# Moving the low half of the V split from VectorE to GpSimd, with a reordered VectorE and GpSimd pipeline step

A Trainium2 kernel in raw Bass, reviewed for correctness before it was run.

## The reference

~~~python
import numpy as np
import jax
import jax.numpy as jnp
def _softmax(x, axis=-1):
    return jax.nn.softmax(x, axis=axis)
def _gelu(x):
    return jax.nn.gelu(x, approximate=True)
def _silu(x):
    return jax.nn.silu(x)
def _sigmoid(x):
    return jax.nn.sigmoid(x)
def _layernorm(x, axis=-1, eps=1e-5):
    m = jnp.mean(x, axis=axis, keepdims=True)
    v = jnp.var(x, axis=axis, keepdims=True)
    return (x - m) / jnp.sqrt(v + eps)
def _scatter_add(tgt, idx, src, axis=0):
    return tgt.at[idx].add(src)
def _segment_sum(src, seg, n):
    return jax.ops.segment_sum(src, seg, n)
kernel_name = 'mk_conv_preact_d1_conv_nhwc128_6d1b78'
def setup_inputs(seed: int = 0):
    np.random.seed(seed)
    _w = jnp.asarray
    def _rec_inputs():
        import jax
        import jax.numpy as jnp
        _gk = jax.random.key(seed)
        x = -0.000125 + 0.9999 * jax.random.normal(jax.random.fold_in(_gk, 1), (16, 64, 256, 128), jnp.float32)
        return x
    x = _rec_inputs()
    def _L0_conv_setup():
        import jax, jax.numpy as jnp
        import numpy as np
        NUM_HEAD = 2
        key = jax.random.key(seed)
        k1, k2, k3 = jax.random.split(key, 3)
        B, G, L, C = (16, 64, 256, 128)
        x = jax.random.normal(k1, (B, G, L, C), dtype=jnp.float32)
        W_qkv = jax.random.normal(k2, (3 * C, C), dtype=jnp.float32) * C ** (-0.5)
        b_qkv = jax.random.normal(k3, (3 * C,), dtype=jnp.float32) * 0.02
        return {'x': x, 'W_qkv': W_qkv, 'b_qkv': b_qkv}
    _L0_conv_all = _L0_conv_setup()
    _L0_conv_in = {k: v for k, v in _L0_conv_all.items() if k in ('W_qkv', 'b_qkv', )}
    del _L0_conv_all
    return {
        "x": x,
        "L0_conv_W_qkv": _L0_conv_in["W_qkv"],
        "L0_conv_b_qkv": _L0_conv_in["b_qkv"],
    }
def reference(x, L0_conv_W_qkv, L0_conv_b_qkv):
    import jax
    import jax.numpy as jnp
    def _L0_conv_ref(x, W_qkv, b_qkv):
        import jax, jax.numpy as jnp
        import numpy as np
        NUM_HEAD = 2
        B, G, L, C = x.shape
        H = NUM_HEAD
        c = C // H
        scale = C ** 0.5
        qkv = jnp.einsum('bglc,dc->bgld', x, W_qkv) + b_qkv
        qkv = qkv.reshape(B, G, L, 3, H, c).transpose(3, 0, 1, 4, 2, 5)
        q, k, v = (qkv[0], qkv[1], qkv[2])
        score = jnp.einsum('bghlc,bghmc->bghlm', q, k) / scale
        score = jax.nn.softmax(score, axis=-1)
        out = jnp.einsum('bghlm,bghmc->bghlc', score, v)
        out = out.transpose(0, 1, 3, 2, 4).reshape(B, G, L, C)
        return out
    def _gn(v, G=32, eps=1e-5):
        B_, H_, W_, C_ = v.shape
        g = v.reshape(B_, H_, W_, G, C_ // G)
        m = jnp.mean(g, axis=(1, 2, 4), keepdims=True)
        s = jnp.var(g, axis=(1, 2, 4), keepdims=True)
        return ((g - m) / jnp.sqrt(s + eps)).reshape(v.shape)
    def _ln_c(v, eps=1e-6):
        m = jnp.mean(v, axis=-1, keepdims=True)
        s = jnp.var(v, axis=-1, keepdims=True)
        return (v - m) / jnp.sqrt(s + eps)
    def _ln_t(v, eps=1e-5):
        m = jnp.mean(v, axis=-1, keepdims=True)
        s = jnp.var(v, axis=-1, keepdims=True)
        return (v - m) / jnp.sqrt(s + eps)
    def _to_tokens(v):
        B_, H_, W_, C_ = v.shape
        return v.reshape(B_, H_ * W_, C_)
    def _from_tokens(t, like):
        return t.reshape(like.shape)
    x = x + _L0_conv_ref(_gn(x), L0_conv_W_qkv, L0_conv_b_qkv)
    return x
_drawn_inputs = setup_inputs
def setup_inputs(seed=0):
    import zlib
    import numpy as np
    out = dict(_drawn_inputs(seed))
    spreads = {}
    factors = {}
    for name, (base, spread) in spreads.items():
        noise = np.random.default_rng([zlib.crc32(name.encode()), seed]).standard_normal(out[name].shape)
        drawn = base * np.exp(spread * noise) if base else spread * noise
        out[name] = jnp.asarray(drawn.astype(out[name].dtype))
    for name, factor in factors.items():
        out[name] = (out[name] * factor).astype(out[name].dtype)
    return out
~~~

## The kernel before

This version passed the check below.

~~~python
import math
from contextlib import ExitStack
import concourse.bass as bass
from concourse import mybir
F32 = mybir.dt.float32
F32R = mybir.dt.float32r
F16 = mybir.dt.float16
I32 = mybir.dt.int32
ALU = mybir.AluOpType
ACT = mybir.ActivationFunctionType
AX = mybir.AxisListType
P = 128
UNROLL = 4
P_SCALE = 2.0 ** 15
V_TOP = 2.0 ** 14
EPS = 1e-5
def groupnorm_attention(nc: bass.Bass, x: bass.AP, w: bass.AP, b: bass.AP, out: bass.AP):
    IMAGES, ROWS, TOK, C = x.shape
    HEADS, GROUPS = 2, 32
    HC = C // HEADS
    GC = C // GROUPS
    J = TOK // P
    BLOCKS = IMAGES * ROWS
    LAST = BLOCKS - 1
    SCALE = 1.0 / math.sqrt(C)
    NORM_COUNT = ROWS * TOK * GC
    HALF_COUNT = ROWS * J * GC // 2
    assert C == P and J == 2 and ROWS * J * GC == 512 and BLOCKS % UNROLL == 0
    FINISH = 12
    STATS_FROM = ROWS - FINISH - GROUPS
    assert STATS_FROM % UNROLL == 0 and FINISH % UNROLL == 0
    X_AHEAD = 2
    MEASURE = "measure"
    LOADS = 4
    LB = ROWS // LOADS
    SETTLE = UNROLL
    LAG = STATS_FROM
    CHUNKS = ROWS // UNROLL
    QK, PAIR = HEADS * J * TOK, HEADS * J * J
    x_img = x.rearrange("n r (p j) c -> n p r (j c)", j=J)
    out_rows = out.rearrange("n r (p j) c -> (n r) p (j c)", j=J)
    with ExitStack() as ctx:
        def sb(name, shape, dt=F32):
            return ctx.enter_context(nc.sbuf_tensor(name, shape, dt))
        def bank(name):
            return ctx.enter_context(nc.psum_tensor(name, [P, 512], F32))
        def sem(name):
            return ctx.enter_context(nc.semaphore(name))
        image = sb("image", [P, 2, ROWS, J * C])
        x_ring = sb("x_ring", [P, 4, J * C])
        y_ring = sb("y_ring", [P, 4, J * C])
        xc = sb("xc", [P, 4, TOK])
        qk = sb("qk", [P, 2, 2, TOK])
        prob = sb("prob", [P, 2, QK])
        p_hi = sb("p_hi", [P, 2, QK], F16)
        p_lo = sb("p_lo", [P, 2, QK], F16)
        pt_hi = sb("pt_hi", [P, 4, PAIR, P], F16)
        pt_lo = sb("pt_lo", [P, 4, PAIR, P], F16)
        v_hi = sb("v_hi", [P, 4, J, HEADS, HC + 1], F16)
        v_lo = sb("v_lo", [P, 4, J, HEADS, HC + 1], F16)
        neg_max = sb("neg_max", [P, 2, HEADS, J])
        rsum = sb("rsum", [P, 2, J * HEADS])
        o_norm = sb("o_norm", [P, 2, J * HEADS, HC])
        ident = sb("ident", [P, P])
        w_in = sb("w_in", [P, 3, C])
        b_in = sb("b_in", [P, 3])
        w_t = sb("w_t", [P, 3, C])
        w_norm = sb("w_norm", [P, 2, 3, C])
        bound = sb("bound", [P, 3])
        v_scale = sb("v_scale", [P, 4])
        spread = sb("spread", [P, 2, P])
        vb_row = sb("vb_row", [P, C])
        vb_hi = sb("vb_hi", [P, C], F16)
        vb_split = sb("vb_split", [P, C], F16)
        half_ones = sb("half_ones", [P, P], F16)
        bn = sb("bn", [P, GROUPS, 2, 3])
        first_bn = sb("first_bn", [P, GROUPS, 2 * LOADS, 3])
        first_dev = sb("first_dev", [P, GROUPS, 2 * LOADS])
        st = sb("st", [P, 6, GROUPS])
        dev = sb("dev", [P, GROUPS, 2])
        wide = sb("wide", [P, 2, GROUPS, GC])
        norm = sb("norm", [P, 2, 2])
        mean_of = sb("mean_of", [P, P])
        var_of = sb("var_of", [P, P])
        xt_bank = bank("xt_bank")
        qk_bank = bank("qk_bank")
        v_bank = bank("v_bank")
        s_bank = [[bank(f"s_bank{m}{h}") for h in range(HEADS)] for m in range(2)]
        o_bank = bank("o_bank")
        o_view = o_bank[:, 0:J * HEADS * (HC + 1)].rearrange("p (a c) -> p a c", c=HC + 1)
        first_in = [sem(f"first_in{i}") for i in range(LOADS)]
        loaded = [sem(f"loaded{i}") for i in range(2)]
        ring_in = sem("ring_in")
        stored = [sem(f"stored{i}") for i in range(2)]
        hi_in = [sem(f"hi_in{i}") for i in range(2)]
        lo_in = [sem(f"lo_in{i}") for i in range(2)]
        xt_done = sem("xt_done")
        xc_done = sem("xc_done")
        qk_done = sem("qk_done")
        qkc_done = sem("qkc_done")
        v_done = sem("v_done")
        vhi_done = sem("vhi_done")
        vlo_done = sem("vlo_done")
        s_done = sem("s_done")
        max_done = [sem(f"max_done{h}") for h in range(HEADS)]
        exp_done = sem("exp_done")
        phi_done = sem("phi_done")
        plo_done = sem("plo_done")
        pv_done = sem("pv_done")
        rsum_done = sem("rsum_done")
        o_done = sem("o_done")
        y_done = sem("y_done")
        bn_done = sem("bn_done")
        stat_step = sem("stat_step")
        stat_mm = sem("stat_mm")
        w_loaded = sem("w_loaded")
        const_done = sem("const_done")
        setup_dve = sem("setup_dve")
        setup_pe = sem("setup_pe")
        waited = sem("waited")
        STAT_STEPS = 23
        MEANS_READY, SQUARES_READY, RSTD_READY = 1, 7, 21
        STAT_AT = J * HEADS * (HC + 1)
        STAT_MM_AT = (0, 2, 6)
        STAT_OPS_AT = {0: ((1,),), 1: ((2,), (3,), (4,), (5,)), 2: ((6,), (7,)), 3: ((8, 9), (10,), (11,), (12,)),
                       4: ((13,), (14,), (15,), (16,)), 5: ((17,), (18,), (19,), (20,)), 6: ((21,),),
                       7: ((22,), (23,))}
        block = ctx.enter_context(nc.Block())
        def known_below(base, n):
            return isinstance(base, int) and base < n
        def landed(base, v):
            return base * 8 + 16 * (v // 2 + 1)
        def wait_apart(eng, what, count):
            eng.wait_ge(what, count).then_inc(waited, 1)
        def schedule(eng, order, share=None, bring=None):
            def step(base, first_row, u, par, row=None, what=None, coming=None):
                def run(lead, stage, *head):
                    v = u + lead
                    if isinstance(base, int) and not 0 <= base + v <= LAST:
                        return
                    if row is None:
                        at = (par, first_row + v)
                    else:
                        at = (par if 0 <= row + lead < ROWS else 1 - par, (row + lead) % ROWS)
                    stage(*head, base, v, at)
                def next_image(place):
                    if what is not None and (place == MEASURE) == (what[0] == MEASURE):
                        share(base, u, par, what, place)
                if coming is not None and u == 0 and bring is not None:
                    bring(base, *coming)
                order(run, next_image)
            def run_image(img, par, first, last):
                final = isinstance(img, int) and img + 2 >= IMAGES
                g = img * ROWS
                start = SETTLE
                if first:
                    start = 2 * UNROLL
                    for i in range(-2 * UNROLL, start):
                        if bring is not None and i >= 0:
                            for c in range(i, CHUNKS - LAG // UNROLL, start):
                                bring(None, 1, 1, c * UNROLL)
                        step(i // UNROLL * UNROLL, i // UNROLL * UNROLL, i % UNROLL, par, None, None,
                             (1, 1, ROWS - LAG + i) if i >= 0 else None)
                else:
                    for i in range(SETTLE):
                        step(g + i // UNROLL * UNROLL, 0, i % UNROLL, par, i, None,
                             None if last else (img + 1, 1 - par, ROWS - LAG + i))
                with eng.Fori(0, (STATS_FROM - start) // UNROLL) as t:
                    for u in range(UNROLL):
                        step(t * UNROLL + g + start, t * UNROLL + start, u, par, None, None,
                             None if last else (img + 1, 1 - par, t * UNROLL + (ROWS - LAG + start), first))
                with eng.Fori(0, GROUPS // UNROLL) as t:
                    for u in range(UNROLL):
                        step(t * UNROLL + g + STATS_FROM, t * UNROLL + STATS_FROM, u, par, None,
                             None if last else (MEASURE, img + 1, t * UNROLL + u),
                             None if final else (img + 2, par, t * UNROLL + (STATS_FROM - LAG)))
                for i in range(FINISH):
                    row = ROWS - FINISH + i
                    step(g + row // UNROLL * UNROLL, 0, row % UNROLL, par, row,
                         None if last else ("finish", img + 1, i), None if final else (img + 2, par, row - LAG))
                if last:
                    for i in range(2 * UNROLL):
                        step(g + ROWS + i // UNROLL * UNROLL, 0, i % UNROLL, par, ROWS + i)
            run_image(0, 0, True, False)
            with eng.Fori(0, IMAGES // 2 - 2) as q:
                for s in range(2):
                    run_image(q * 2 + (1 + s), 1 - s, False, False)
            for img in range(IMAGES - 3, IMAGES):
                run_image(img, img % 2, False, img == IMAGES - 1)
        @block.sync
        def _(sp):
            def transpose_high(base, v, at):
                if not known_below(base, 4 - v):
                    wait_apart(sp, pv_done, base + (v - 3))
                wait_apart(sp, phi_done, base + (v + 1))
                sp.dma_start_transpose(pt_hi[:, v % 4, :, :], p_hi[:, v % 2, :]).then_inc(hi_in[v % 2], 16)
            def transpose_low(base, v, at):
                wait_apart(sp, plo_done, base + (v + 1))
                sp.dma_start_transpose(pt_lo[:, v % 4, :, :], p_lo[:, v % 2, :]).then_inc(lo_in[v % 2], 16)
            def store(base, v, at):
                if v % 2:
                    return
                k = v % 4 // 2
                sp.wait_ge(y_done, base + (v + 2))
                sp.dma_start(out_rows[bass.ds(base + v, 2)].rearrange("r p c -> p r c"),
                             y_ring[:, 2 * k:2 * k + 2, :]).then_inc(stored[k], 16)
            sp.dma_start(w_in[:, :, :], w.rearrange("(t d) c -> d t c", d=P)).then_inc(w_loaded, 16)
            for t in range(3):
                sp.dma_start(b_in[:, t:t + 1], b[t * P:(t + 1) * P].rearrange("(d a) -> d a", a=1)).then_inc(w_loaded, 16)
            for part in range(LOADS):
                sp.dma_start(image[:, 0, part * LB:(part + 1) * LB, :],
                             x_img[0, :, part * LB:(part + 1) * LB, :]).then_inc(first_in[part], 16)
            def order(run, next_image):
                run(-2, transpose_low)
                run(-6, store)
                run(-1, transpose_high)
            schedule(sp, order)
            for k in range(2):
                sp.wait_ge(stored[k], 16 * BLOCKS // 4)
        @block.tensor
        def _(pe):
            def x_transpose(base, v, at):
                m = v % 4
                pe.wait_ge(ring_in, base + (v + 1))
                if not known_below(base, 1 - v):
                    pe.wait_ge(xc_done, base + v)
                for j in range(J):
                    mm = pe.transpose(xt_bank[:, j * P:(j + 1) * P], x_ring[:, m, j * C:(j + 1) * C], ident[:, :])
                mm.then_inc(xt_done, 1)
            def project_qk(base, v, at):
                pe.wait_ge(xc_done, base + (v + 1))
                if not known_below(base, 1 - v):
                    pe.wait_ge(qkc_done, base + v)
                for t in range(2):
                    mm = pe.matmul(qk_bank[:, t * TOK:(t + 1) * TOK], w_norm[:, at[0], t, :], xc[:, v % 4, :],
                                   start=True, stop=True)
                mm.then_inc(qk_done, 1)
            def project_v(base, v, at):
                if not known_below(base, 1 - v):
                    pe.wait_ge(vlo_done, base + v)
                pe.matmul(v_bank[:, 0:J * C], half_ones[:, :], vb_split[:, :].unsqueeze(1).broadcast_to([P, J, C]),
                          start=True, stop=False)
                for j in range(J):
                    mm = pe.matmul(v_bank[:, j * C:(j + 1) * C], xc[:, v % 4, j * P:(j + 1) * P],
                                   w_norm[:, at[0], 2, :], start=False, stop=(j == J - 1))
                mm.then_inc(v_done, 1)
            def scores(base, v, at):
                pe.wait_ge(qkc_done, base + (v + 1))
                if not known_below(base, 2 - v):
                    pe.wait_ge(exp_done, base + (v - 1))
                m = v % 2
                for a in range(J):
                    for h in range(HEADS):
                        c = slice(h * HC, (h + 1) * HC)
                        mm = pe.matmul(s_bank[m][h][:, a * TOK:(a + 1) * TOK], qk[c, m, 0, a * P:(a + 1) * P],
                                       qk[c, m, 1, :], start=True, stop=True)
                mm.then_inc(s_done, 1)
            def values(base, v, at):
                pe.wait_ge(hi_in[v % 2], landed(base, v))
                pe.wait_ge(lo_in[v % 2], landed(base, v))
                pe.wait_ge(vlo_done, base + (v + 1))
                if not known_below(base, 1 - v):
                    pe.wait_ge(o_done, base + v)
                m = v % 4
                for h in range(HEADS):
                    for a in range(J):
                        for j in range(J):
                            i = (h * J + a) * J + j
                            for n, (pp, vv) in enumerate(((pt_lo, v_hi), (pt_hi, v_lo), (pt_hi, v_hi))):
                                mm = pe.matmul(o_view[:, a * HEADS + h, :], pp[:, m, i, :], vv[:, m, j, h, :],
                                               start=(j == 0 and n == 0), stop=(j == J - 1 and n == 2))
                mm.then_inc(pv_done, 1)
            def statistics(n, part):
                if part == 0:
                    pe.wait_ge(stat_step, n + MEANS_READY)
                    pe.matmul(o_bank[:, STAT_AT:STAT_AT + GROUPS], mean_of[:, :], st[:, 0, :],
                              start=True, stop=True).then_inc(stat_mm, 1)
                elif part == 1:
                    pe.wait_ge(stat_step, n + SQUARES_READY)
                    pe.matmul(o_bank[:, STAT_AT:STAT_AT + GROUPS], var_of[:, :], st[:, 3, :], start=True, stop=True)
                    pe.transpose(o_bank[:, STAT_AT + GROUPS:STAT_AT + GROUPS + P],
                                 wide[:, 0, :, :].rearrange("p g c -> p (g c)"), ident[:, :]).then_inc(stat_mm, 1)
                else:
                    pe.wait_ge(stat_step, n + RSTD_READY)
                    pe.transpose(o_bank[:, STAT_AT:STAT_AT + P],
                                 wide[:, 1, :, :].rearrange("p g c -> p (g c)"), ident[:, :]).then_inc(stat_mm, 1)
            pe.wait_ge(const_done, 13)
            pe.wait_ge(setup_dve, 5)
            for t in range(3):
                pe.transpose(s_bank[0][0][:, t * P:(t + 1) * P], w_in[:, t, :], ident[:, :])
            for i in range(2):
                mm = pe.transpose(s_bank[0][1][:, i * P:(i + 1) * P], spread[:, i, :], ident[:, :])
            mm.then_inc(setup_pe, 1)
            for part in range(3):
                statistics(0, part)
            pe.wait_ge(stat_step, STAT_STEPS)
            def share(base, u, par, what, place):
                if what[0] == "finish" and what[2] in STAT_MM_AT:
                    pe.wait_ge(o_done, base + (u - 3))
                    statistics(what[1] * STAT_STEPS, STAT_MM_AT.index(what[2]))
            def order(run, next_image):
                run(0, scores)
                run(+1, project_qk)
                run(0, project_v)
                next_image(0)
                run(-3, values)
                run(+3, x_transpose)
            schedule(pe, order, share)
        @block.scalar
        def _(act):
            def x_copy(base, v, at):
                act.wait_ge(xt_done, base + (v + 1))
                if not known_below(base, 4 - v):
                    act.wait_ge(v_done, base + (v - 3))
                act.activation(xc[:, v % 4, :], xt_bank[:, 0:TOK], ACT.Identity,
                               bias=norm[:, at[0], 0:1]).then_inc(xc_done, 1)
            def qk_copy(base, v, at):
                act.wait_ge(qk_done, base + (v + 1))
                if not known_below(base, 2 - v):
                    act.wait_ge(s_done, base + (v - 1))
                for t in range(2):
                    ins = act.activation(qk[:, v % 2, t, :], qk_bank[:, t * TOK:(t + 1) * TOK], ACT.Identity,
                                         bias=b_in[:, t:t + 1])
                ins.then_inc(qkc_done, 1)
            def v_high(base, v, at):
                act.wait_ge(v_done, base + (v + 1))
                if not known_below(base, 4 - v):
                    act.wait_ge(pv_done, base + (v - 3))
                act.activation(v_hi[:, v % 4, :, :, 0:HC],
                               v_bank[:, 0:J * C].rearrange("p (j h c) -> p j h c", j=J, h=HEADS),
                               ACT.Copy).then_inc(vhi_done, 1)
            def exponent(h, base, v, at):
                m = v % 2
                act.wait_ge(max_done[h], base + (v + 1))
                if h == 0 and not known_below(base, 2 - v):
                    act.wait_ge(plo_done, base + (v - 1))
                for a in range(J):
                    c = (h * J + a) * TOK
                    ins = act.activation(prob[:, m, c:c + TOK], s_bank[m][h][:, a * TOK:(a + 1) * TOK], ACT.Exp,
                                         bias=neg_max[:, m, h, a:a + 1])
                if h == HEADS - 1:
                    ins.then_inc(exp_done, 1)
            act.wait_ge(setup_dve, 16)
            def share(base, u, par, what, place):
                if what[0] == "finish" and what[2] == FINISH - X_AHEAD:
                    act.wait_ge(stat_step, (what[1] + 1) * STAT_STEPS)
            def order(run, next_image):
                next_image(0)
                run(-1, exponent, 0)
                run(-1, exponent, 1)
                run(+2, x_copy)
                run(+1, qk_copy)
                run(0, v_high)
            def bring(base, img, par, row, free=False):
                if not (free or base is None or known_below(base, LAG)):
                    act.wait_ge(y_done, base - (LAG - UNROLL))
                rows = bass.ds(row, UNROLL)
                act.dma_start(image[:, par, rows, :], x_img[img, :, rows, :]).then_inc(loaded[par], 16)
            schedule(act, order, share, bring)
        @block.vector
        def _(dve):
            def row_max(h, base, v, at):
                m = v % 2
                dve.wait_ge(s_done, base + (v + 1))
                if not known_below(base, 2 - v):
                    dve.wait_ge(exp_done, base + (v - 1))
                dve.tensor_reduce(neg_max[:, m, h, :], s_bank[m][h][:, :].rearrange("p (a k) -> p a k", a=J),
                                  AX.X, ALU.max, negate=True).then_inc(max_done[h], 1)
            def p_low(base, v, at):
                dve.wait_ge(phi_done, base + (v + 1))
                if not known_below(base, 2 - v):
                    dve.wait_ge(lo_in[v % 2], landed(base, v - 2))
                dve.scalar_tensor_tensor(out=p_lo[:, v % 2, :], in0=prob[:, v % 2, :], scalar=P_SCALE,
                                         in1=p_hi[:, v % 2, :], op0=ALU.mult,
                                         op1=ALU.subtract).then_inc(plo_done, 1)
            def v_low(base, v, at):
                dve.wait_ge(vhi_done, base + (v + 1))
                dve.tensor_tensor(v_lo[:, v % 4, :, :, 0:HC],
                                  v_bank[:, 0:J * C].rearrange("p (j h c) -> p j h c", j=J, h=HEADS),
                                  v_hi[:, v % 4, :, :, 0:HC], ALU.subtract).then_inc(vlo_done, 1)
            def sums(base, v, at):
                dve.wait_ge(pv_done, base + (v + 1))
                dve.reciprocal(rsum[:, v % 2, :], o_view[:, :, HC]).then_inc(rsum_done, 1)
            def divide(base, v, at):
                m = v % 2
                dve.wait_ge(rsum_done, base + (v + 1))
                if not known_below(base, 2 - v):
                    dve.wait_ge(y_done, base + (v - 1))
                dve.scalar_tensor_tensor(out=o_norm[:, m, :, :], in0=o_view[:, :, 0:HC], scalar=v_scale[:, 2:3],
                                         in1=rsum[:, m, :].unsqueeze(2).broadcast_to([P, J * HEADS, HC]),
                                         op0=ALU.mult, op1=ALU.mult).then_inc(o_done, 1)
            def measure(group, par):
                dve.bn_stats(bn[:, bass.ds(group, 1), :, :].rearrange("p g a b -> p (g a b)"),
                             image[:, par, :, :].rearrange("p r (j c) -> p (r j) c", j=J)[:, :, bass.ds(group * GC, GC)]
                             ).then_inc(bn_done, 1)
            def measure_first(part, group):
                ins = dve.bn_stats(first_bn[:, group, 2 * part:2 * part + 2, :].rearrange("p a b -> p (a b)"),
                                   image[:, 0, part * LB:(part + 1) * LB, :].rearrange(
                                       "p r (j c) -> p (r j) c", j=J)[:, :, group * GC:(group + 1) * GC])
                if part == LOADS - 1:
                    ins.then_inc(bn_done, 1)
            def statistics(n, images, par, k, parts, bn, dev):
                if k > 1:
                    dve.wait_ge(stat_step, n + (k - 1))
                if k == 1:
                    dve.wait_ge(bn_done, (images + 1) * GROUPS)
                    ins = dve.tensor_reduce(st[:, 0, :], bn[:, :, :, 1], AX.X, ALU.add)
                elif k == 2:
                    dve.wait_ge(stat_mm, images * 3 + 1)
                    ins = dve.tensor_scalar(st[:, 1, :], o_bank[:, STAT_AT:STAT_AT + GROUPS], 2.0 / parts, None, ALU.mult)
                elif k == 3:
                    ins = dve.tensor_tensor(dev[:, :, :], bn[:, :, :, 1],
                                            st[:, 1, :].unsqueeze(2).broadcast_to([P, GROUPS, parts]), ALU.subtract)
                elif k == 4:
                    ins = dve.tensor_tensor(dev[:, :, :], dev[:, :, :], dev[:, :, :], ALU.mult)
                elif k == 5:
                    ins = dve.scalar_tensor_tensor(out=dev[:, :, :], in0=dev[:, :, :], scalar=HALF_COUNT * 2.0 / parts,
                                                   in1=bn[:, :, :, 2], op0=ALU.mult, op1=ALU.add)
                elif k == 6:
                    ins = dve.tensor_reduce(st[:, 3, :], dev[:, :, :], AX.X, ALU.add)
                elif k == 7:
                    ins = dve.tensor_scalar(wide[:, 0, :, :], st[:, 1, :].unsqueeze(2).broadcast_to([P, GROUPS, GC]),
                                            -1.0, None, ALU.mult)
                elif k == 8:
                    dve.wait_ge(stat_mm, images * 3 + 2)
                    ins = dve.tensor_scalar(st[:, 4, :], o_bank[:, STAT_AT:STAT_AT + GROUPS], EPS, None, ALU.add)
                elif k == 9:
                    ins = dve.tensor_copy(norm[:, par, 0:1], o_bank[:, STAT_AT + GROUPS:STAT_AT + GROUPS + 1])
                elif k == 10:
                    ins = dve.tensor_scalar(st[:, 2, :].bitcast(I32), st[:, 4, :].bitcast(I32), 1, None,
                                            ALU.logical_shift_right)
                elif k == 11:
                    ins = dve.tensor_scalar(st[:, 5, :].bitcast(I32), st[:, 2, :].bitcast(I32), -1.0,
                                            float(0x5F3759DF), ALU.mult, ALU.add)
                elif k in (12, 15, 18):
                    ins = dve.tensor_tensor(st[:, 2, :], st[:, 5, :], st[:, 5, :], ALU.mult)
                elif k in (13, 16, 19):
                    ins = dve.scalar_tensor_tensor(out=st[:, 2, :], in0=st[:, 2, :], scalar=-0.5,
                                                   in1=st[:, 4, :], op0=ALU.mult, op1=ALU.mult)
                elif k in (14, 17, 20):
                    ins = dve.scalar_tensor_tensor(out=st[:, 5, :], in0=st[:, 2, :], scalar=1.5,
                                                   in1=st[:, 5, :], op0=ALU.add, op1=ALU.mult)
                elif k == 21:
                    ins = dve.tensor_copy(wide[:, 1, :, :], st[:, 5, :].unsqueeze(2).broadcast_to([P, GROUPS, GC]))
                elif k == 22:
                    dve.wait_ge(stat_mm, images * 3 + 3)
                    ins = dve.tensor_copy(norm[:, par, 1:2], o_bank[:, STAT_AT:STAT_AT + 1])
                else:
                    assert k == STAT_STEPS
                    ins = dve.tensor_scalar(w_norm[:, par, :, :], w_t[:, :, :], norm[:, par, 1:2], None, ALU.mult)
                ins.then_inc(stat_step, 1)
            n = [0]
            def chain(ins):
                n[0] += 1
                ins.then_inc(setup_dve, 1)
                dve.wait_ge(setup_dve, n[0])
            dve.wait_ge(w_loaded, 64)
            chain(dve.tensor_scalar(w_in[:, 0, :], w_in[:, 0, :], SCALE, None, ALU.mult))
            dve.tensor_reduce(bound[:, 0:1], w_in[:, 2, :], AX.X, ALU.add, apply_absolute_value=True)
            chain(dve.tensor_reduce(bound[:, 1:2], b_in[:, 2:3], AX.X, ALU.add, apply_absolute_value=True))
            chain(dve.tensor_scalar(bound[:, 2:3], bound[:, 0:1], math.sqrt(NORM_COUNT), bound[:, 1:2],
                                    ALU.mult, ALU.add))
            dve.wait_ge(const_done, 4)
            chain(dve.tensor_scalar(spread[:, 0, :], mean_of[:, :], 0.0, bound[:, 2:3], ALU.mult, ALU.add))
            chain(dve.tensor_scalar(spread[:, 1, :], mean_of[:, :], 0.0, b_in[:, 2:3], ALU.mult, ALU.add))
            dve.wait_ge(setup_pe, 1)
            chain(dve.tensor_reduce(v_scale[:, 0:1], s_bank[0][1][:, 0:P], AX.X, ALU.max))
            chain(dve.tensor_scalar(v_scale[:, 0:1], v_scale[:, 0:1], 2.0 ** -60, None, ALU.max))
            chain(dve.tensor_scalar(v_scale[:, 1:2].bitcast(I32), v_scale[:, 0:1].bitcast(I32), 0x7F800000, None,
                                    ALU.bitwise_and))
            chain(dve.tensor_scalar(v_scale[:, 2:3], v_scale[:, 1:2], 1.0 / V_TOP, None, ALU.mult))
            chain(dve.reciprocal(v_scale[:, 3:4], v_scale[:, 2:3]))
            chain(dve.tensor_copy(w_t[:, 0:2, :], s_bank[0][0][:, 0:2 * P].rearrange("p (t c) -> p t c", t=2)))
            chain(dve.tensor_scalar(w_t[:, 2, :], s_bank[0][0][:, 2 * P:3 * P], v_scale[:, 3:4], None, ALU.mult))
            chain(dve.tensor_scalar(vb_row[:, :], s_bank[0][1][:, P:2 * P], v_scale[:, 3:4], None, ALU.mult))
            chain(dve.tensor_copy(vb_hi[:, :], vb_row[:, :]))
            chain(dve.tensor_tensor(vb_split[:, :], vb_row[:, :], vb_hi[:, :], ALU.subtract))
            chain(dve.tensor_scalar(b_in[:, 0:1], b_in[:, 0:1], SCALE, None, ALU.mult))
            chain(dve.tensor_copy(vb_split[0:P // 2, :], vb_hi[0:P // 2, :]))
            assert n[0] == 17
            for part in range(LOADS):
                dve.wait_ge(first_in[part], 16)
                for group in range(GROUPS):
                    measure_first(part, group)
            for k in range(1, STAT_STEPS + 1):
                statistics(0, 0, 0, k, 2 * LOADS, first_bn, first_dev)
            dve.wait_ge(stat_step, STAT_STEPS)
            def share(base, u, par, what, place):
                if what[0] == MEASURE:
                    if u == 0:
                        dve.wait_ge(loaded[1 - par], (what[1] - 1 + par) * (8 * CHUNKS)
                                    + (1 - par) * (16 * CHUNKS))
                    measure(what[2], 1 - par)
                elif what[0] == "finish":
                    ops = STAT_OPS_AT.get(what[2], ())
                    if place < len(ops):
                        for k in ops[place]:
                            statistics(what[1] * STAT_STEPS, what[1], 1 - par, k, 2, bn, dev)
                    elif place == 0 and what[2] == FINISH - X_AHEAD:
                        dve.wait_ge(stat_step, (what[1] + 1) * STAT_STEPS)
            def order(run, next_image):
                run(-4, sums)
                next_image(0)
                run(-2, p_low)
                next_image(1)
                next_image(2)
                run(-4, divide)
                run(-1, v_low)
                run(0, row_max, 0)
                run(0, row_max, 1)
                next_image(3)
                next_image(MEASURE)
            schedule(dve, order, share)
        @block.gpsimd
        def _(pool):
            def p_high(base, v, at):
                if not known_below(base, 2 - v):
                    wait_apart(pool, hi_in[v % 2], landed(base, v - 2))
                    wait_apart(pool, plo_done, base + (v - 1))
                wait_apart(pool, exp_done, base + (v + 1))
                pool.tensor_scalar(p_hi[:, v % 2, :], prob[:, v % 2, :], P_SCALE, 1.0, ALU.mult,
                                   ALU.mult).then_inc(phi_done, 1)
            def refill(base, v, at):
                par, row = at
                if not known_below(base, 4 - v):
                    wait_apart(pool, xt_done, base + (v - 3))
                pool.tensor_copy(x_ring[:, v % 4, :],
                                 image[:, par, bass.ds(row, 1), :].rearrange("p a c -> p (a c)")).then_inc(ring_in, 1)
            def finish(base, v, at):
                par, row = at
                m = v % 4
                pool.wait_ge(o_done, base + (v + 1))
                if not known_below(base, 4 - v):
                    pool.wait_ge(stored[m // 2], base * 4 + 16 * (v // 4))
                pool.tensor_tensor(y_ring[:, m, :], image[:, par, bass.ds(row, 1), :].rearrange("p a c -> p (a c)"),
                                   o_norm[:, v % 2, :, :].rearrange("p a c -> p (a c)"), ALU.add).then_inc(y_done, 1)
            pool.memset(ident[:, :], 0.0).then_inc(const_done, 1)
            pool.memset(mean_of[:, :], 1.0 / (2 * P)).then_inc(const_done, 1)
            pool.memset(var_of[:, :], 1.0 / NORM_COUNT).then_inc(const_done, 1)
            pool.wait_ge(const_done, 3)
            pool.affine_select(out=ident[:, :], in_=ident[:, :], compare_op=ALU.not_equal, fill=1.0, base=0,
                               pattern=[[-1, P]], channel_multiplier=1).then_inc(const_done, 1)
            for m in range(4):
                pool.memset(v_hi[:, m, :, :, HC:HC + 1], 1.0).then_inc(const_done, 1)
                pool.memset(v_lo[:, m, :, :, HC:HC + 1], 0.0).then_inc(const_done, 1)
            pool.memset(half_ones[:, :], 2.0 / P).then_inc(const_done, 1)
            pool.wait_ge(first_in[0], 16)
            def order(run, next_image):
                run(-4, finish)
                run(+5, refill)
                run(-1, p_high)
            schedule(pool, order)
_INS = ["x", "L0_conv_W_qkv", "L0_conv_b_qkv"]
def kernel(**inputs):
    import numpy as _np
    import concourse.bacc as _bacc
    from concourse import mybir as _mybir
    from concourse.bass_utils import run_bass_kernel_spmd as _run
    nc = _bacc.Bacc("TRN2", target_bir_lowering=False, num_devices=1)
    arrays, args = {}, []
    for name in _INS:
        a = _np.ascontiguousarray(inputs[name])
        arrays[f"in_{name}_dram"] = a
        args.append(nc.dram_tensor(f"in_{name}_dram", a.shape, _mybir.dt.from_np(a.dtype), kind="ExternalInput").ap())
    shape = inputs["x"].shape
    args.append(nc.dram_tensor("out_0_dram", shape, _mybir.dt.float32, kind="ExternalOutput").ap())
    groupnorm_attention(nc, *args)
    r = _run(nc, [arrays], core_ids=[0])
    return r.results[0]["out_0_dram"]
~~~

## The change

The change takes the fp16 residual of V off VectorE, which also carries the softmax maxima, the P residual, the normalisation and the next image's statistics. ScalarE now evacuates `v_bank` twice, once in fp32 to a two-slot `v_full` and once in fp16 to `v_hi`, and GpSimd subtracts the two to form `v_lo`. TensorE can therefore reuse `v_bank` as soon as ScalarE is done with it. The per-step orders on VectorE and GpSimd are rearranged so that `p_low` and `p_high` come first and the transposes of P can start earlier.

~~~diff
--- before.py
+++ after.py
@@ -55,8 +55,9 @@
         p_hi = sb("p_hi", [P, 2, QK], F16)
         p_lo = sb("p_lo", [P, 2, QK], F16)
         pt_hi = sb("pt_hi", [P, 4, PAIR, P], F16)
         pt_lo = sb("pt_lo", [P, 4, PAIR, P], F16)
+        v_full = sb("v_full", [P, 2, J, HEADS, HC])
         v_hi = sb("v_hi", [P, 4, J, HEADS, HC + 1], F16)
         v_lo = sb("v_lo", [P, 4, J, HEADS, HC + 1], F16)
         neg_max = sb("neg_max", [P, 2, HEADS, J])
         rsum = sb("rsum", [P, 2, J * HEADS])
@@ -236,9 +237,9 @@
                                    start=True, stop=True)
                 mm.then_inc(qk_done, 1)
             def project_v(base, v, at):
                 if not known_below(base, 1 - v):
-                    pe.wait_ge(vlo_done, base + v)
+                    pe.wait_ge(vhi_done, base + v)
                 pe.matmul(v_bank[:, 0:J * C], half_ones[:, :], vb_split[:, :].unsqueeze(1).broadcast_to([P, J, C]),
                           start=True, stop=False)
                 for j in range(J):
                     mm = pe.matmul(v_bank[:, j * C:(j + 1) * C], xc[:, v % 4, j * P:(j + 1) * P],
@@ -325,11 +326,13 @@
             def v_high(base, v, at):
                 act.wait_ge(v_done, base + (v + 1))
                 if not known_below(base, 4 - v):
                     act.wait_ge(pv_done, base + (v - 3))
-                act.activation(v_hi[:, v % 4, :, :, 0:HC],
-                               v_bank[:, 0:J * C].rearrange("p (j h c) -> p j h c", j=J, h=HEADS),
-                               ACT.Copy).then_inc(vhi_done, 1)
+                bank_view = v_bank[:, 0:J * C].rearrange("p (j h c) -> p j h c", j=J, h=HEADS)
+                if not known_below(base, 2 - v):
+                    act.wait_ge(vlo_done, base + (v - 1))
+                act.activation(v_full[:, v % 2, :, :, :], bank_view, ACT.Copy)
+                act.activation(v_hi[:, v % 4, :, :, 0:HC], bank_view, ACT.Copy).then_inc(vhi_done, 1)
             def exponent(h, base, v, at):
                 m = v % 2
                 act.wait_ge(max_done[h], base + (v + 1))
                 if h == 0 and not known_below(base, 2 - v):
@@ -372,13 +375,8 @@
                     dve.wait_ge(lo_in[v % 2], landed(base, v - 2))
                 dve.scalar_tensor_tensor(out=p_lo[:, v % 2, :], in0=prob[:, v % 2, :], scalar=P_SCALE,
                                          in1=p_hi[:, v % 2, :], op0=ALU.mult,
                                          op1=ALU.subtract).then_inc(plo_done, 1)
-            def v_low(base, v, at):
-                dve.wait_ge(vhi_done, base + (v + 1))
-                dve.tensor_tensor(v_lo[:, v % 4, :, :, 0:HC],
-                                  v_bank[:, 0:J * C].rearrange("p (j h c) -> p j h c", j=J, h=HEADS),
-                                  v_hi[:, v % 4, :, :, 0:HC], ALU.subtract).then_inc(vlo_done, 1)
             def sums(base, v, at):
                 dve.wait_ge(pv_done, base + (v + 1))
                 dve.reciprocal(rsum[:, v % 2, :], o_view[:, :, HC]).then_inc(rsum_done, 1)
             def divide(base, v, at):
@@ -498,15 +496,14 @@
                             statistics(what[1] * STAT_STEPS, what[1], 1 - par, k, 2, bn, dev)
                     elif place == 0 and what[2] == FINISH - X_AHEAD:
                         dve.wait_ge(stat_step, (what[1] + 1) * STAT_STEPS)
             def order(run, next_image):
+                run(-2, p_low)
+                next_image(1)
                 run(-4, sums)
                 next_image(0)
-                run(-2, p_low)
-                next_image(1)
                 next_image(2)
                 run(-4, divide)
-                run(-1, v_low)
                 run(0, row_max, 0)
                 run(0, row_max, 1)
                 next_image(3)
                 next_image(MEASURE)
@@ -519,8 +516,12 @@
                     wait_apart(pool, plo_done, base + (v - 1))
                 wait_apart(pool, exp_done, base + (v + 1))
                 pool.tensor_scalar(p_hi[:, v % 2, :], prob[:, v % 2, :], P_SCALE, 1.0, ALU.mult,
                                    ALU.mult).then_inc(phi_done, 1)
+            def v_low(base, v, at):
+                pool.wait_ge(vhi_done, base + (v + 1))
+                pool.tensor_tensor(v_lo[:, v % 4, :, :, 0:HC], v_full[:, v % 2, :, :, :], v_hi[:, v % 4, :, :, 0:HC],
+                                   ALU.subtract).then_inc(vlo_done, 1)
             def refill(base, v, at):
                 par, row = at
                 if not known_below(base, 4 - v):
                     wait_apart(pool, xt_done, base + (v - 3))
@@ -545,11 +546,12 @@
                 pool.memset(v_lo[:, m, :, :, HC:HC + 1], 0.0).then_inc(const_done, 1)
             pool.memset(half_ones[:, :], 2.0 / P).then_inc(const_done, 1)
             pool.wait_ge(first_in[0], 16)
             def order(run, next_image):
+                run(0, p_high)
+                run(0, v_low)
+                run(+6, refill)
                 run(-4, finish)
-                run(+5, refill)
-                run(-1, p_high)
             schedule(pool, order)
 _INS = ["x", "L0_conv_W_qkv", "L0_conv_b_qkv"]
 def kernel(**inputs):
     import numpy as _np
~~~

## The check

The check is the build for the chip, then a run in the instruction-level simulator with its race detector on. The run must end, and the outputs must be finite and agree with the reference within bounds. The ways it can end:

A. it passes
B. a data race: two accesses to the same memory (SBUF, PSUM or DRAM) that nothing orders, a PSUM bank conflict among them
C. a semaphore race: a wait that different increments can meet, or an increment or clear that is not ordered with a wait and can change what the wait sees
D. deadlock or hang: instructions wait on each other for ever, whether the build finds the cycle, the simulator stops, or the run times out
E. NaN or inf turns up in an output or on the way
F. wrong values: finite, but they differ from the reference by more than the check allows
G. a read of memory that was never written or still holds another tile's data, or an access out of bounds
H. the build refuses the kernel: no space, an operand or instruction that the hardware rules do not allow, or a check of the builder such as low-precision accumulation
I. the chip stops the program with an error

## The review, before the run

**VectorE order and the statistics chain (least trust).** The new `order` runs `run(-2, p_low)`, `next_image(1)`, `run(-4, sums)`, `next_image(0)`, `next_image(2)`. The argument of `next_image` is an index into `STAT_OPS_AT`, so place 1 is now emitted before place 0. The statistics are a serial chain on one semaphore: `if k > 1: dve.wait_ge(stat_step, n + (k - 1))`, and every op ends in `ins.then_inc(stat_step, 1)`. Only VectorE increments `stat_step`.

With numbers for image 0 preparing image 1, `n = 1 * 23 = 23`:
- Setup runs k = 1..23 in a plain loop and leaves `stat_step` at 23.
- Finish step 0 (row 52) has only `((1,),)`. Op 1 needs `bn_done >= 64`, which is 32 from `measure_first` plus 32 from `measure`. It runs, and `stat_step` becomes 24.
- Finish step 1 (row 53) has `((2,), (3,), (4,), (5,))`. Place 1 comes first, so op 3 waits for `stat_step >= 25`.
- The increment to 25 belongs to op 2, which sits behind that wait in the same in-order queue.

VectorE stops for ever. `sums(49)` and `divide(49)` are never issued, so `o_done` stalls, then `values`, `finish`, the stores and the other engines. Finish step 2 (7 before 6) and step 3 (10 before 8 and 9) have the same inversion. Nothing else can raise `stat_step`.

The remaining question is whether something fails before row 53.

**`v_full` (2 slots).** ScalarE writes it and GpSimd reads it after `pool.wait_ge(vhi_done, base + (v + 1))`. The increment is on the second activation of the same engine, the pattern `qk_copy` already uses. Reuse is guarded by `act.wait_ge(vlo_done, base + (v - 1))`, so `v_low(v-2)` is done. Safe.

**`v_hi`, `v_lo` (4 slots).** `values` waits for `vlo_done`, which follows `vhi_done`. `v_high` waits for `pv_done >= v-3` before overwriting, and `v_low` inherits that through `vhi_done`. Safe.

**`v_bank`.** VectorE no longer reads it. `project_v` waits for `vhi_done >= v`, after both ScalarE reads of the previous row. No bank conflict.

**GpSimd queue.** Step i is now `p_high(i)`, `v_low(i)`, `refill(i+6)`, `finish(i-4)`.
- `p_high(i)` needs `exponent(i)` from ScalarE step i+1, which needs nothing GpSimd issues later.
- `refill(i+6)` is needed by `x_transpose` at TensorE step i+3, and it waits for `xt_done` of row i+2, issued at TensorE step i-1.
- `divide(v)` needs `finish(v-2)`, issued at GpSimd step v+2; `divide(v)` sits in VectorE step v+4.
- `v_high(v)` needs `v_low(v-2)`, which is ready.

Consistent offsets exist for all five engines, so the steady state has no cycle.

**Prologue.** `refill(0)` falls at i = -6, inside the prologue from -8. The first four refills need no wait, and rows 0..15 are covered by `first_in[0]`. Later rows follow `xt_done`, which comes after VectorE waited for all loads.

**`p_hi`, `p_lo`, `prob`, `x_ring`, `y_ring`, `o_norm`.** Their waits are unchanged in row terms. `landed(base, v - 2)` gives the right counts, because only the lead moved.

**DMA semaphores.** `hi_in`, `lo_in` and `stored` still have one transfer in flight each.

**Space.** `v_full` adds 2 KiB per partition for about 201 KiB in all, under the roughly 208 KiB that the Trainium skill's SBUF page calls usable on trn2.

**Operands.** GpSimd touches only SBUF here. The subtract takes fp32 and fp16 and writes fp16, as VectorE did, over the same view shapes.

**Numerics.** The `ACT.Copy` to fp32 keeps the PSUM value, so the residual is the same as before.

Chances: A 2%, B 2%, C 1%, D 92%, E 0.5%, F 1%, G 0.5%, H 1%, I 0%.

Forecast: D

## The result

The version deadlocked.

~~~text
DeadlockException: Deadlock detected!
simulate(): machine quiescent with 42 timeline(s) still parked — deadlock:
  core 0 I-13199: parked on SemWait { wait: SyncWait { sync_type: semaphore, id: 131, ant_name: Some("stat_step"), wait_mode: sem_ge_imm, wait_value: Some(25), wait_reg: None }, receive_overhead_ns: 7 }
  core 0 I-13201: parked on DeviceAcquire { device: Engine { engine: DVE, component: WAIT_STAGE }, role: OTHER, parts: DeviceParts { mask: 65535, mode: 0 } }
  core 0 I-13203: parked on DeviceAcquire { device: Engine { engine: DVE, component: WAIT_STAGE }, role: OTHER, parts: DeviceParts { mask: 65535, mode: 0 } }
  core 0 I-16554: parked on SemWait { wait: SyncWait { sync_type: semaphore, id: 123, ant_name: Some("exp_done"), wait_mode: sem_ge_imm, wait_value: Some(54), wait_reg: None }, receive_overhead_ns: 8 }
  core 0 I-221: parked on SemWait { wait: SyncWait { sync_type: semaphore, id: 125, ant_name: Some("plo_done"), wait_mode: sem_ge_imm, wait_value: Some(53), wait_reg: None }, receive_overhead_ns: 0 }
  core 0 I-2371: parked on DeviceAcquire { device: Engine { engine: PE, component: WAIT_STAGE }, role: OTHER, parts: DeviceParts { mask: 65535, mode: 0 } }
  core 0 I-2371: parked on SemWait { wait: SyncWait { sync_type: semaphore, id: 128, ant_name: Some("o_done"), wait_mode: sem_ge_imm, wait_value: Some(50), wait_reg: None }, receive_overhead_ns: 29 }
  core 0 I-2372: parked on DeviceAcquire { device: Engine { engine: PE, component: WAIT_STAGE }, role: OTHER, parts: DeviceParts { mask: 65535, mode: 0 } }
  core 0 I-2373: parked on DeviceAcquire { device: Engine { engine: PE, component: WAIT_STAGE }, role: OTHER, parts: DeviceParts { mask: 65535, mode: 0 } }
  core 0 I-2374: parked on DeviceAcquire { device: Engine { engine: PE, component: WAIT_STAGE }, role: OTHER, parts: DeviceParts { mask: 65535, mode: 0 } }
  core 0 I-2375: parked on DeviceAcquire { device: Engine { engine: PE, component: WAIT_STAGE }, role: OTHER, parts: DeviceParts { mask: 65535, mode: 0 } }
  core 0 I-2376: parked on DeviceAcquire { device: Engine { engine: PE, component: WAIT_STAGE }, role: OTHER, parts: DeviceParts { mask: 65535, mode: 0 } }
  core 0 I-2377: parked on DeviceAcquire { device: Engine { engine: PE, component: WAIT_STAGE }, role: OTHER, parts: DeviceParts { mask: 65535, mode: 0 } }
  core 0 I-2378: parked on DeviceAcquire { device: Engine { engine: PE, component: WAIT_STAGE }, role: OTHER, parts: DeviceParts { mask: 65535, mode: 0 } }
  core 0 I-2382: parked on DeviceAcquire { device:
~~~

## The repair

A later version passed the same check. Against the failing version:

~~~diff
--- before.py
+++ after.py
@@ -498,11 +498,11 @@
                         dve.wait_ge(stat_step, (what[1] + 1) * STAT_STEPS)
             def order(run, next_image):
                 run(-2, p_low)
-                next_image(1)
                 run(-4, sums)
                 next_image(0)
+                next_image(1)
+                run(-4, divide)
                 next_image(2)
-                run(-4, divide)
                 run(0, row_max, 0)
                 run(0, row_max, 1)
                 next_image(3)
~~~

## Why

**The fault.** `next_image(place)` passes `place` to `share`, which picks an entry of `STAT_OPS_AT` and emits those statistics ops at that point of the VectorE step. The ops are one serial chain. Each begins with `if k > 1: dve.wait_ge(stat_step, n + (k - 1))` and ends with `ins.then_inc(stat_step, 1)`, and no other engine increments `stat_step`. Places must therefore be called in rising order. The changed `order` calls `next_image(1)` ahead of `next_image(0)`.

**The arithmetic.**
- Setup runs k = 1..23, so `stat_step` is 23. Image 0 prepares image 1 with `n = 23`.
- Finish step 0 is row 52 and holds `((1,),)`, place 0 only. Op 1 raises `stat_step` to 24.
- Finish step 1 is row 53 and holds `((2,), (3,), (4,), (5,))`. In VectorE's queue, `p_low(51)` is first, op 3 second, `sums(49)` third and op 2 fourth.
- The waiter, op 3, needs 23 + 2 = 25. The holder, op 2, would make the 25 but stands behind it in the same queue.

The message has `stat_step` with `wait_value: Some(25)`. Of all waits on `stat_step`, only k = 3 with n = 23 asks for 25: for image 1 TensorE asks for 24, 30 and 44, ScalarE for 46. Two more entries are parked on the DVE `WAIT_STAGE`.

**The other parked waits follow.**
- TensorE, `o_done` 50: `values(50)` in step 53 needs `divide(49)`, which VectorE would issue in row 53's step.
- GpSimd, `exp_done` 54: `p_high(53)` needs `exponent(53)`, which needs `row_max(53)`, behind the stall.
- Sync, `plo_done` 53: `transpose_low(52)` needs `p_low(52)`, one VectorE step later.

**The repair.** It moves `next_image(1)` to directly after `next_image(0)`. Places again run 0, 1, 2, 3, so every op's predecessor is ahead of it in the queue. This is a cure: the cycle is gone and no wait was weakened.

The repair also moves `run(-4, divide)` ahead of `next_image(2)`. That has no part in the deadlock, since place order is the same either way. By the code it is harmless: the ops that read `o_bank` are 2, 8, 9 and 22, all at place 0, still between `sums` and `divide`. The `next_image(1)` move alone was not run.

Another order deserves care. Putting place 0 in front of `sums` would also restore the chain, but op 2 could then read `o_bank` while `values` writes it, because `sums` carries the `pv_done` wait. Not run.

Everything else in the change stays in the repaired version, which passed: `v_full`, the two ScalarE copies, `v_low` on GpSimd, the new GpSimd order and `p_low` first on VectorE. None of it caused the failure.

**Not settled.** The printed list is cut off and does not give the value of `stat_step`; 24 comes from the code. The inversions in later finish steps (2, 3, 4, 5 and 7) were never reached.

## On a chip

The kernel would be expected to hang on a chip too, though that was not run. The Trainium skill's TensorE page gives VectorE a strict FIFO queue, so op 3 would hold back the op 2 it waits for, and the execute would end in a timeout.

## The review in hindsight

The review named the fault, the row and the semaphore value, and chose the right letter. The deciding step was to read `next_image`'s argument as an index into `STAT_OPS_AT` and then to count: "Place 1 comes first, so op 3 waits for `stat_step >= 25`", with the increment to 25 "behind that wait in the same in-order queue". The tool printed that same 25.

It then looked for an earlier failure in the prologue, the `v_full` reuse and the GpSimd offsets, and found none. The run supports this: the other waits that can be placed stand at rows 50 to 53, where the row-53 stall leaves them. Its list of further inversions (steps 2 and 3) leaves out steps 4, 5 and 7, which changes nothing.

## What to carry to other kernels

When calls are reordered in an engine's step, check whether any of them emits part of a chain whose links wait on one semaphore that the same engine, and no other, increments. Such links must stay in order in that engine's in-order queue, because a wait placed ahead of the increment it needs can then never be met. An argument that looks like a label may be a position in that chain, so expand it for a real trip and write down the semaphore value at each link. Work that runs only near the end of an image, as the finish rows do here, can hide the fault until many trips have gone well.
